# A change to a kernel

A Trainium2 kernel in raw Bass. Each change is traced through the code before it is run; then its result is given, and at the end why.

## The inputs

From the reference program:

~~~python
kernel_name = 'mk_seq_postln_d1_jaxref_r4_0bc02e'
~~~

The reference program's inputs, by name, type and shape:

~~~text
L0_attn_x: float32 [2, 2048, 256]
L0_attn_Wq: float32 [1024, 256]
L0_attn_Wk: float32 [1024, 256]
L0_attn_Wv: float32 [1024, 256]
L0_attn_Wo: float32 [256, 1024]
L0_attn_Wg: float32 [16, 256]
L0_attn_Wb: float32 [16, 256]
L0_attn_cq_w: float32 [1024, 1, 4]
L0_attn_cq_b: float32 [1024]
L0_attn_ck_w: float32 [1024, 1, 4]
L0_attn_ck_b: float32 [1024]
L0_attn_cv_w: float32 [1024, 1, 4]
L0_attn_cv_b: float32 [1024]
L0_ffn_gate_w: float32 [64, 256]
L0_ffn_gate_b: float32 [64]
L0_ffn_w1: float32 [64, 176, 256]
L0_ffn_w2: float32 [64, 256, 176]
L0_ffn_w3: float32 [64, 176, 256]
L0_ffn_ws1: float32 [352, 256]
L0_ffn_ws2: float32 [256, 352]
L0_ffn_ws3: float32 [352, 256]
~~~

## The kernel

This version passes the check below. Parts that the changes do not touch are left out, as marked.

~~~python
from contextlib import ExitStack
import concourse.bass as bass
from concourse import mybir
F32 = mybir.dt.float32
I32 = mybir.dt.int32
ALU = mybir.AluOpType
ACT = mybir.ActivationFunctionType
AX = mybir.AxisListType
NB, T, D = 2, 2048, 256
H, HD = 16, 64
NPAIR = H // 2
NTOK = NB * T
NTILE = NTOK // 128
C = 64
TAPS = 4
SPAN = 256
NSPAN = T // SPAN
NM = NSPAN * NPAIR
NG = NM // 2
SUB = 16
LANE = SUB * C + SUB
UNIT = C // SUB * LANE
REGION = 32 * UNIT
WCOLS = 2 * 3 * 128 + (TAPS + 1) * C
E, K, CAP, I = 64, 6, 128, 176
SI = 2 * I
NSLOT = E * CAP
# ... lines 28 to 35 stand in the diff
    return bass.AP(t, first * row + offset, [[row, count], *[list(d) for d in dims]])
def half(i):
    return (64 * i, 64)
class Memory:
    pass
def gates_phase(nc, a, s):
    sem = s.sem
    with ExitStack() as own:
        def sb(name, cols):
            return own.enter_context(nc.sbuf_tensor(f"gates_{name}", [128, cols], F32))
        def bank(name, banks=1):
            return own.enter_context(nc.psum_tensor(f"gates_{name}", [128, 512 * banks], F32))
        xs = sb("xs", NSPAN * 1024)
        wg = sb("wg", 64)
        z, za, ze = sb("z", 1024), sb("za", 1024), sb("ze", 1024)
        rows, erows = sb("rows", 512), sb("erows", 4 * 130)
        zero = sb("zero", (128 + NTOK) * D // 512)
        ROWS = (128 + NTOK) * D // 128
# ... lines 54 to 60 stand in the diff
        block = own.enter_context(nc.Block())
        @block.sync
        def _(sp):
            sp.dma_start(wg[:, :], a["wg"]).then_inc(w_in, 16)
            for j in range(NSPAN):
                sp.dma_start(xs[:, j * 1024:j * 1024 + 1024], a["xt"][j, :, :]).then_inc(x_in[j], 16)
# ... lines 67 to 72 stand in the diff
                             zero[:, 0:2 * REGION // 128]).then_inc(cleared, 16)
            for part in range(4):
                sp.dma_start(bass.AP(s.acc[1], part * ROWS // 4, [[ROWS, 128], [1, ROWS // 4]]),
# ... lines 76 to 85 stand in the diff
                for hf in range(2):
                    sp.dma_start(bass.AP(s.eg_rows, k * 16 * 1040 + hf * 260, [[520, 32], [65, 4], [1, 65]]),
                                 view(erows, k * 130 + hf * 65, (1, 65))).then_inc(rows_out, 16)
            sp.wait_ge(rows_out, 256)
            sp.wait_ge(cleared, 128)
        @block.tensor
        def _(pe):
            pe.wait_ge(w_in, 16)
            for j in range(NSPAN):
                pe.wait_ge(x_in[j], 16)
                for b in range(NB):
                    for c in range(4):
                        for ch in range(2):
                            for sh in range(2):
                                mm = pe.matmul(view(p_z, b * 512 + (j * 4 + c) * 16, (1, 16), parts=half(sh)),
                                               view(xs, j * 1024 + ch * 512 + b * 256 + c * C, (1, C)),
                                               view(wg, ch * 32 + (sh ^ b) * 16, (1, 16)), start=ch == 0, stop=ch == 1)
                mm.then_inc(logits, 1)
            pe.wait_ge(const_in, 32)
            pe.wait_ge(dve, 7)
            pe.matmul(p_cum[:, :], s.const[:, C_INCL:C_INCL + 128], g, start=True, stop=True).then_inc(sums, 1)
            pe.matmul(p_suf[:, :], s.const[:, C_SUF:C_SUF + 128], g, start=True, stop=True).then_inc(sums, 1)
            for b, blocks in ((0, C_SAME), (1, C_SWAP)):
                pe.matmul(view(p_end, b * 256, (4, NM), (1, 4)), s.const[:, blocks:blocks + 128],
                          view(z, b * 4, (8, NM), (1, 4)), start=True, stop=True).then_inc(sums, 1)
            pe.wait_ge(dve, 8)
            for k in range(4):
                pe.transpose(p_row[:, k * 128:k * 128 + 128], za[:, k * 128:k * 128 + 128],
                             s.const[:, C_ID:C_ID + 128]).then_inc(sums, 1)
        @block.vector
        def _(ve):
# ... lines 117 to 122 left out
            ve.tensor_scalar(za[:, :], z[:, :], -1.0, None, ALU.mult).then_inc(dve, 1)
            ve.wait_ge(dve, 5)
            ve.tensor_tensor(za[:, :], za[:, :], z[:, :], ALU.max).then_inc(dve, 1)
            ve.wait_ge(act, 2)
# ... lines 127 to 134 stand in the diff
            ve.wait_ge(sums, 8)
            ve.tensor_copy(rows[:, :], p_row[:, :]).then_inc(dve, 1)
        @block.scalar
        def _(ac):
            ac.wait_ge(dve, 6)
            ac.activation(ze[:, :], za[:, :], ACT.Exp, scale=-1.0).then_inc(act, 1)
            ac.wait_ge(act, 1)
# ... lines 142 to 154 stand in the diff
            po.memset(zero[:, :], 0.0).then_inc(pool, 1)
            po.memset(s.state[:, :], 0.0).then_inc(pool, 1)
            po.memset(s.carry[:, :], 0.0).then_inc(pool, 1)
            po.memset(s.half_power[:, :], 0.5).then_inc(pool, 1)
# ... lines 159 to 164 stand in the diff
        def sb(name, cols):
            return own.enter_context(nc.sbuf_tensor(f"delta_{name}", [128, cols], F32))
        def two(name, cols):
            return [sb(f"{name}{i}", cols) for i in range(2)]
        def bank(name, banks=1):
            return own.enter_context(nc.psum_tensor(f"delta_{name}", [128, 512 * banks], F32))
        def both(name):
# ... lines 172 to 183 stand in the diff
        xt_in, w_in, r_in, eg_in, kk_out = both("xt_in"), both("w_in"), both("r_in"), both("eg_in"), both("kk_out")
# ... lines 185 to 190 stand in the diff
            sem(f"d_{n}") for n in ("squared", "kv_out", "rt_out", "u_out", "o_done", "xit_out"))
        conv_k, conv_q, gated, masked, norms, recip = (
# ... lines 193 to 200 stand in the diff
        def ring(m):
            return m % 8 * 1024
        def is_macro(m):
            return 0 <= m < NM
        def inverse_macro(t):
            return t - 5
        def chain_step(t, part):
            group, c = (t - 7) // 2, (t - 7) % 2 * 2 + part
            return (group, c) if 0 <= group < NG else None
# ... lines 210 to 212 left out
        @block.sync
        def _(sp):
            def load_rows(m):
# ... lines 216 to 224 stand in the diff
                    sp.wait_ge(gated, m - 1)
                for h in range(2):
                    sp.dma_start(view(eg[e], 0, (260, 2), (1, 260), parts=half(h)),
                                 bass.AP(s.eg_rows, m * 1040 + h * 260,
# ... lines 229 to 239 left out
            def store_kk(m):
# ... lines 241 to 244 left out
                for sh in range(2):
                    sp.dma_start(bass.AP(s.n_scratch[group % 2], (m % 2 * 16 + sh * 8) * UNIT, [[C, C], [UNIT, 8], [1, C]]),
                                 view(kkq, ring(m), (C, 8), (1, C), parts=half(sh))).then_inc(kk_out[group % 2], 16)
            def load_blocks(group):
# ... lines 249 to 251 left out
                sp.dma_start(view(kb, 0, (SUB, SUB), (1, SUB)),
                             bass.AP(s.n_scratch[group % 2], 0, [[LANE, 128], [C, SUB], [1, SUB]])).then_inc(kb_in, 16)
# ... lines 254 to 273 left out
            def store_o(group):
                src, at = o[group % 2], first_pair(group) * 128 * NTOK + group * 2 // NPAIR * SPAN
# ... lines 276 to 278 left out
                for sh in range(2):
                    sp.dma_start(bass.AP(s.ot, at + (sh ^ 1) * 64 * NTOK + T, [[NTOK, 64], [128 * NTOK, 2], [1, SPAN]]),
                                 view(src, 512, (SPAN, 2), (1, SPAN), parts=half(sh))).then_inc(o_out[group % 2], 16)
# ... lines 282 to 285 left out
            for t in range(SLOTS):
# ... lines 287 to 302 left out
                if t % 2 == 0 and 0 <= (t - 4) // 2 < NG:
                    store_inverse((t - 4) // 2)
                    load_inverse(t - 4)
            store_o(NG - 1)
            for i in range(2):
                sp.wait_ge(o_out[i], 48 * NG // 2)
        @block.tensor
# ... lines 310 to 317 stand in the diff
                    if m >= 1:
                        pe.wait_ge(tap_q, m)
                    pe.wait_ge(w_in[e], 16 * (m // 2 + 1))
                    if m % NPAIR == 0:
                        pe.wait_ge(xt_in[m // 8 % 2], 16 * (m // 16 + 1))
                for ch in range(2):
                    mm = pe.matmul(p_j[:, :], w[e][:, (ch * 3 + n) * 128:(ch * 3 + n) * 128 + 128],
                                   xt[m // 8 % 2][:, ch * 512:ch * 512 + 512], start=ch == 0, stop=ch == 1)
                mm.then_inc(done, 1)
            def turn(m):
# ... lines 328 to 330 left out
                pe.wait_ge(conv_k, 3 * m + 3)
# ... lines 332 to 337 left out
                pe.wait_ge(carried, m + 1)
                for c in range(4):
                    for tap in range(TAPS + 1):
                        for b, h in QUADS:
                            token = view(hist[e], 518 + b * 259 + c * C + tap, (1, C), parts=half(h))
                            if tap == TAPS:
                                token = view(const, C_ONES, (1, C), parts=half(h))
                            mm = pe.matmul(view(p_xy, b * 512 + 256 + c * C, (1, C), parts=half(h ^ b)), token,
# ... lines 346 to 351 stand in the diff
                pe.wait_ge(kv_out, m + 1)
                for c in range(4):
                    for b, h in QUADS:
                        at = b * 256 + c * C
                        mm = pe.matmul(view(p_xy, b * 512 + c * 128, (1, 128), parts=half(h ^ b)),
# ... lines 357 to 384 stand in the diff
                    pe.wait_ge(s_out, n)
                if c == 0:
                    pe.wait_ge(gated, group * 2 + 2)
                for q in range(2):
                    for b, h in QUADS:
                        mm = pe.matmul(view(p_c, b * 512 + q * C, (1, C), parts=half(h ^ b)),
                                       view(kqg, ring(group * 2 + q) + b * 256 + c * C, (1, C), parts=half(h)),
                                       view(state, ((pair + q) * 2 + b) * C, (1, C), parts=half(h)), start=True, stop=True)
                mm.then_inc(ks, 1)
# ... lines 394 to 397 left out
                for q in range(2):
                    for b, h in QUADS:
                        mm = pe.matmul(view(p_d, b * 512 + q * 256 + c * C, (1, C), parts=half(h ^ b)),
                                  view(state, ((pair + q) * 2 + b) * C, (1, C), parts=half(h)),
                                  view(kqg, ring(group * 2 + q) + 512 + b * 256 + c * C, (1, C), parts=half(h)),
                                  start=c == 0 and q == 0, stop=False, skip_group_check=True)
                mm.then_inc(qs, 1)
            def chain_solve(group, c):
                n = group * 4 + c
# ... lines 407 to 412 stand in the diff
                            mm = pe.matmul(view(p_c, b * 512 + 128 + q * C, (1, C), parts=half(sh)),
                                           view(kkq, ring(group * 2 + q) + b * 256 + c * C, (1, C), parts=half(sh)),
                                           view(r, (b * 2 + q) * C, (1, C), parts=half(sh)), start=True, stop=True)
                mm.then_inc(tr, 1)
            def chain_update(group, c):
                n = group * 4 + c
                pe.wait_ge(u_out, n + 1)
                if c == 0:
                    pe.wait_ge(kp_out, group * 2 + 2)
                for q in range(2):
                    for b, h in QUADS:
                        mm = pe.matmul(view(p_c, b * 512 + 256 + q * C, (1, C), parts=half(h)),
                                       view(kpv, ring(group * 2 + q) + b * 256 + c * C, (1, C), parts=half(h ^ b)),
                                       view(u, (b * 2 + q) * C, (1, C), parts=half(h ^ b)), start=True, stop=True)
                mm.then_inc(ds, 1)
# ... lines 428 to 430 left out
                for q in range(2):
                    for b in range(NB):
                        for sh in range(2):
                            mm = pe.matmul(view(p_d, b * 512 + q * 256 + c * C, (1, C), parts=half(sh)),
# ... lines 435 to 437 left out
                mm.then_inc(pu, 1)
            for t in range(SLOTS):
                m, before, mi = t, t - 1, inverse_macro(t)
# ... lines 441 to 443 left out
                if is_macro(m):
# ... lines 445 to 447 left out
                if is_macro(mi):
                    inverse_r(mi)
                if one:
# ... lines 451 to 456 stand in the diff
                    chain_state(*two_)
                if is_macro(m):
                    project(m, 1, proj_v)
                if two_:
                    chain_solve(*two_)
                if is_macro(mi):
                    inverse_ry1(mi)
# ... lines 464 to 472 left out
        def _(ve):
            def conv(m, i, tapped, done):
                e = m % 2
                out = view(kq[e], i * 512, (256, 2), (1, 256))
                for tap in (2, 1, 0):
                    if tap == 2:
                        ve.wait_ge(tapped, m + 1)
                        ve.wait_ge(carried, m + 1)
                    else:
                        ve.wait_ge(done, 3 * m + 2 - tap)
                    column = (m % NPAIR * 2 + i) * (TAPS + 1) + tap
                    ve.scalar_tensor_tensor(out, view(hist[e], i * 2 * 518 + tap, (259, 2), (1, 256)),
                                            cw[:, column:column + 1], out, ALU.mult, ALU.add).then_inc(done, 1)
            def gate(m):
                e = m % 2
                ve.wait_ge(eg_in[e], 32 * (m // 2 + 1))
                ve.wait_ge(conv_k, 3 * m + 3)
# ... lines 490 to 492 left out
                ve.tensor_tensor(view(kqg, ring(m), (512, 2), (C, 8), (1, C)), view(kq[e], 0, (512, 2), (C, 8), (1, C)),
                                 view(eg[e], 0, (1, 2), (C + 1, 8), (1, C)), ALU.mult).then_inc(gated, 1)
            def lengths(m):
                ve.wait_ge(squared, m + 1)
                if m >= 1:
                    ve.wait_ge(small, m)
                ve.tensor_reduce(n2[:, :], view(sq, 0, (C, 8), (1, C)), AX.X, ALU.add).then_inc(norms, 1)
            def inverse_lengths(m):
                ve.wait_ge(clipped, m + 1)
                ve.reciprocal(rn[:, :], n2[:, :]).then_inc(recip, 1)
            def mask(m):
                e = m % 2
                ve.wait_ge(prods, m + 1)
                ve.wait_ge(weighted, m + 1)
                if m >= 8:
                    ve.wait_ge(pu, (m // 2 - 3) * 4)
                ve.tensor_tensor(view(kkq, ring(m), (C, 8), (512, 2), (1, C)), view(p_xy, 0, (128, 8), (C, 2), (1, C)),
                                 view(ex[e], 0, (C + 1, 8), (1, 2), (1, C)), ALU.mult).then_inc(masked, 1)
            def substitute(group, rows):
                for row in rows:
                    i, left, at = row + 1, SUB - 1 - row, group * 30 + row * 2
                    if row == 0:
                        ve.wait_ge(kb_in, 16 * (group + 1))
                        ve.wait_ge(xi_set, group + 1)
                    else:
                        ve.wait_ge(subst, at)
                    ve.tensor_tensor(view(outer, 0, (left, i), (1, left)), view(xi, row, (SUB, i), (0, left)),
                                     view(kb, row * SUB + row + 1, (0, i), (1, left)), ALU.mult).then_inc(subst, 1)
# ... lines 521 to 529 stand in the diff
                if c == 0:
                    ve.wait_ge(vp_out, group * 2 + 2)
                ve.tensor_tensor(view(r, 0, (128, 2), (C, 2), (1, C)),
                                 view(kpv, ring(group * 2) + 512 + c * C, (256, 2), (1024, 2), (1, C)),
                                 view(p_c, 0, (512, 2), (C, 2), (1, C)), ALU.subtract).then_inc(r_out, 1)
            def update(group, c):
                n = group * 4 + c
                ve.wait_ge(ds, n + 1)
                ve.wait_ge(sd_out, n + 1)
                ve.tensor_tensor(view(state, first_pair(group) * 128, (C, 2), (128, 2), (1, C)),
                                 view(sd, 0, (128, 2), (C, 2), (1, C)),
                                 view(p_c, 256, (512, 2), (C, 2), (1, C)), ALU.add).then_inc(s_out, 1)
            for t in range(SLOTS):
# ... lines 543 to 576 stand in the diff
        def _(ac):
            def history(m, n, projected, done):
                e = m % 2
                ac.wait_ge(projected, m + 1)
                if n == 0 and m >= 2:
                    ac.wait_ge(conv_k, 3 * (m - 1))
                    ac.wait_ge(saved, m - 1)
# ... lines 584 to 588 left out
                if done is not None:
                    op.then_inc(done, 1)
            def last_tap(m, i, done):
# ... lines 592 to 594 left out
                    ac.wait_ge(gated, m - 1)
                ac.activation(kq[e][:, i * 512:i * 512 + 512], p_j[:, :], ACT.Identity, bias=cw[:, column + 4:column + 5],
# ... lines 597 to 606 stand in the diff
                    ac.wait_ge(norms, m)
                ac.activation(view(sq, 0, (256, 2), (1, 256)), view(p_xy, 0, (512, 2), (1, 256)), ACT.Square).then_inc(squared, 1)
                if m >= 8:
                    ac.wait_ge(ds, (m // 2 - 3) * 4)
                ac.activation(view(kpv, ring(m), (256, 2), (512, 2), (1, 256)),
# ... lines 612 to 618 stand in the diff
            def turn_inverse(group):
                ac.wait_ge(subst, 30 * (group + 1))
                if group >= 1:
                    ac.wait_ge(x_out[(group - 1) % 2], 32 * ((group - 1) // 2 + 1))
                ac.activation(view(xit, 0, (SUB, SUB), (1, SUB)), view(xi, 0, (1, SUB), (SUB, SUB)), ACT.Copy).then_inc(xit_out, 1)
            def output(group):
# ... lines 625 to 627 left out
                ac.activation(view(o[group % 2], 0, (512, 2), (1, 512)), view(p_d, 0, (512, 2), (1, 512)), ACT.Copy,
                              scale=HD ** -0.5).then_inc(o_done, 1)
# ... lines 630 to 637 stand in the diff
                    solved(*one)
                if is_macro(m):
                    last_tap(m, 0, tap_k)
                if is_macro(mi):
# ... lines 642 to 647 stand in the diff
                    history(m, 1, proj_v, hist_v)
                if two_:
# ... lines 650 to 652 left out
                if is_macro(m):
# ... lines 654 to 656 left out
        def _(po):
            def carry_in(m):
# ... lines 659 to 662 left out
                if m >= NPAIR:
                    po.wait_ge(saved, m - NPAIR + 1)
                po.tensor_copy(view(hist[e], 0, (259, 6), (1, 3)),
                               view(carry, m % NPAIR * 18, (3, 6), (1, 3))).then_inc(carried, 1)
# ... lines 667 to 688 stand in the diff
            def factors(m):
                po.wait_ge(recip, m + 1)
                po.tensor_tensor(bp[:, :], s.beta[:, m * 8:m * 8 + 8], rn[:, :], ALU.mult).then_inc(clipped_bp, 1)
                po.tensor_tensor(fk[:, :], s.kd[:, m * 8:m * 8 + 8], rn[:, :], ALU.mult).then_inc(clipped_bp, 1)
            def weight(m):
                e = m % 2
                po.wait_ge(exped, m + 1)
                po.wait_ge(clipped_bp, 2 * m + 1)
                po.tensor_tensor(view(ex[e], 1, (C + 1, 8), (1, C)), view(ex[e], 1, (C + 1, 8), (1, C)),
                                 view(bp, 0, (1, 8), (0, C)), ALU.mult).then_inc(weighted, 1)
            def scale_keys(m):
                po.wait_ge(kv_out, m + 1)
                po.wait_ge(clipped_bp, 2 * m + 2)
                po.tensor_tensor(view(kpv, ring(m), (C, 8), (1, C)), view(kpv, ring(m), (C, 8), (1, C)),
                                 view(fk, 0, (1, 8), (0, C)), ALU.mult).then_inc(kp_out, 1)
            def scale_values(m):
                po.tensor_tensor(root[:, :], n2[:, :], view(s.half_power, 0, (0, 8)), ALU.pow).then_inc(small, 1)
                po.wait_ge(small, m + 1)
                po.tensor_tensor(view(kpv, ring(m) + 512, (C, 8), (1, C)), view(kpv, ring(m) + 512, (C, 8), (1, C)),
                                 view(root, 0, (1, 8), (0, C)), ALU.mult).then_inc(vp_out, 1)
            def decay_state(group, c):
# ... lines 710 to 712 left out
                po.tensor_tensor(view(sd, 0, (128, 2), (C, 2), (1, C)),
                                 view(state, first_pair(group) * 128, (C, 2), (128, 2), (1, C)),
                                 view(s.eg_end, group * 16 + c, (4, 2), (8, 2), (0, C)), ALU.mult).then_inc(sd_out, 1)
            clipped_bp = sem("d_factors")
            for t in range(SLOTS):
                m, before, mi = t, t - 1, inverse_macro(t)
# ... lines 719 to 723 left out
                if is_macro(mi):
                    off_diagonal(mi)
                if is_macro(before):
                    carry_out(before)
                if t % 2 and 0 <= (t - 3) // 2 < NG:
                    group = (t - 3) // 2
# ... lines 730 to 737 stand in the diff
                    clip(before)
                    factors(before)
                    weight(before)
                    scale_keys(before)
                    scale_values(before)
def expert_weights(sp, a, s, e):
    at = e % s.ahead
    sp.dma_start(s.w13[:, at * 704:at * 704 + 704], a["w13"][e, :, :]).then_inc(s.w13_in[at], 16)
    sp.dma_start(s.w2[0:88, at * 512:at * 512 + 512], a["w2"][e, :, :]).then_inc(s.w2_in[at], 16)
def mix_phase(nc, a, s):
    sem = s.sem
    with ExitStack() as own:
        def sb(name, cols, dt=F32):
            return own.enter_context(nc.sbuf_tensor(f"mix_{name}", [128, cols], dt))
# ... lines 752 to 759 left out
        ot, xr, y1, x1t, xz = some(2, "ot", 2048), some(2, "xr", D), some(2, "y1", D), some(2, "x1t", D), some(2, "xz", D)
# ... lines 761 to 768 left out
        wo_in, weights_in, preset = sem("m_wo_in"), sem("m_weights_in"), sem("m_preset")
# ... lines 770 to 773 left out
        y1_out, st_out, mv_out, negmax_out, rsum_out, score_out, biased_out, m8_out, m6_out, rep_out, mask_out = (
            sem(f"m_{n}") for n in ("y1_out", "st_out", "mv_out", "negmax_out", "rsum_out", "score_out", "biased_out",
                                    "m8_out", "m6_out", "rep_out", "mask_out"))
# ... lines 777 to 835 left out
        def _(pe):
            def project(i):
# ... lines 838 to 842 left out
                for p in range(NPAIR):
                    mm = pe.matmul(p_y[i % 2][:, 0:D], ot[i // 2 % 2][:, p * 256 + i % 2 * 128:p * 256 + i % 2 * 128 + 128],
                                   wo[:, p * D:p * D + D], start=p == 0, stop=p == NPAIR - 1)
                mm.then_inc(y_done, 1)
            def route(i):
# ... lines 848 to 852 left out
                for ch in range(2):
                    mm = pe.matmul(p_g[:, 0:E], x1t[i % 2][:, ch * 128:ch * 128 + 128], gw[:, ch * E:ch * E + E],
# ... lines 855 to 864 left out
            def shared_up(i):
                for wt, dst, free, done in ((ws1, p_h1, silu, up1), (ws3, p_h3, h_out, up3)):
                    if i >= 1:
                        pe.wait_ge(free, i)
                    for piece in range(3):
                        for ch in range(2):
                            mm = pe.matmul(dst[:, piece * 128:piece * 128 + 128],
# ... lines 872 to 874 left out
            def shared_down(i):
# ... lines 876 to 878 left out
                for piece in range(3):
                    mm = pe.matmul(p_z[:, 0:D], ht[:, piece * 128:piece * 128 + 128], ws2[:, piece * D:piece * D + D],
                                   start=piece == 0, stop=piece == 2)
                mm.then_inc(down, 1)
            def turn(i):
# ... lines 884 to 886 left out
                for ch in range(2):
                    mm = pe.transpose(p_t[:, ch * 128:ch * 128 + 128], x1[i % 4][:, ch * 128:ch * 128 + 128], ident)
# ... lines 889 to 1041 left out
def expert_phase(nc, a, s):
    sem = s.sem
    with ExitStack() as own:
        def sb(name, cols, dt=F32):
            return own.enter_context(nc.sbuf_tensor(f"expert_{name}", [128, cols], dt))
# ... lines 1047 to 1058 left out
        HALF = I // 2
# ... lines 1060 to 1069 left out
        def _(po):
# ... lines 1071 to 1076 left out
            def add(e):
# ... lines 1078 to 1092 left out
        def _(pe):
            def turn(e):
# ... lines 1095 to 1097 left out
                for ch in range(2):
                    mm = pe.transpose(p_x[e % 2][:, ch * 128:ch * 128 + 128], xb[e % 4][:, ch * 128:ch * 128 + 128], ident)
                mm.then_inc(turned, 1)
            def hidden(e):
                at = e % s.ahead
# ... lines 1103 to 1106 left out
                for piece in range(4):
                    for ch in range(2):
                        mm = pe.matmul(p_h[e % 2][0:HALF, piece * 128:piece * 128 + 128],
# ... lines 1110 to 1112 left out
            def output(e):
                at = e % s.ahead
# ... lines 1115 to 1118 left out
                for piece in range(2):
                    mm = pe.matmul(p_y[e % 2][:, 0:D], ht[e % 2][0:HALF, piece * 128:piece * 128 + 128],
# ... lines 1121 to 1143 left out
        def _(ac):
# ... lines 1145 to 1154 left out
            def weighted(e):
# ... lines 1156 to 1167 left out
def combine_phase(nc, a, s, out):
    sem = s.sem
    with ExitStack() as own:
        def two(name, cols):
            return [own.enter_context(nc.sbuf_tensor(f"combine_{name}{i}", [128, cols], F32)) for i in range(2)]
        first, second, total, res = two("first", 1024), two("second", 1024), two("total", 1024), two("res", 1024)
        st, mv, rstd, shift = two("st", 24), two("mv", 8), two("rstd", 4), two("shift", 4)
        loaded, stored = [sem(f"c_loaded{i}") for i in range(2)], [sem(f"c_stored{i}") for i in range(2)]
        summed, st_out, mv_out, eps, power, mean, shifted, done = (
# ... lines 1177 to 1212 left out
        def _(po):
            for g in range(GROUPS):
# ... lines 1215 to 1221 left out
                po.tensor_scalar(shift[e][:, :], view(mv[e], 0, (2, 4)), -1.0, None, ALU.mult).then_inc(mean, 1)
                po.wait_ge(power, g + 1)
                po.wait_ge(mean, g + 1)
                po.tensor_tensor(shift[e][:, :], shift[e][:, :], rstd[e][:, :], ALU.mult).then_inc(shifted, 1)
        @block.scalar
        def _(ac):
            for g in range(GROUPS):
# ... lines 1229 to 1232 left out
                for k in range(4):
                    ac.activation(res[e][:, k * D:k * D + D], total[e][:, k * D:k * D + D], ACT.Identity,
                                  bias=shift[e][:, k:k + 1], scale=rstd[e][:, k:k + 1]).then_inc(done, 1)
def program(nc, a, out):
    with ExitStack() as ctx:
        s = Memory()
        def sb(name, cols, dt=F32):
            return ctx.enter_context(nc.sbuf_tensor(name, [128, cols], dt))
        def dram(name, shape, dt=F32):
            return nc.dram_tensor(name, shape, dt, kind="Internal")
        s.sem = lambda name: nc.alloc_semaphore(name=name)
        s.const = sb("const", C_END)
        s.minus_half, s.half_power = sb("minus_half", 1), sb("half_power", 1)
        s.g_rows = dram("g_rows", [NM * 1024])
        s.eg_rows = dram("eg_rows", [NM * 1040])
# ... lines 1248 to 1250 left out
        s.x1 = dram("x1", [128 + NTOK, D + E])
        s.tok = dram("slot_tokens", [NSLOT, 1], I32)
        s.acc = [dram(f"acc{i}", [128 + NTOK, D]) for i in range(2)]
# ... lines 1254 to 1260 stand in the diff
            delta_phase(nc, a, s)
        s.ahead = 12
        s.w13, s.w2 = sb("w13", s.ahead * 704), sb("w2", s.ahead * 512)
        s.w13_in = [s.sem(f"w13_in{i}") for i in range(s.ahead)]
        s.w2_in = [s.sem(f"w2_in{i}") for i in range(s.ahead)]
# ... lines 1266 to 1268 left out
def constants():
    import numpy as np
    c = np.zeros((128, C_END), np.float32)
    i, j = np.indices((128, 128))
    same = i // C == j // C
    c[:, C_ID:C_ID + 128] = i == j
    c[:, C_INCL:C_INCL + 128] = same & (i <= j)
    c[:, C_SUF:C_SUF + 128] = same & (i > j)
# ... lines 1277 to 1288 stand in the diff
    from concourse.bass_utils import run_bass_kernel_spmd
    g = {k.removeprefix("L0_"): np.asarray(v) for k, v in inputs.items()}
    f = np.ascontiguousarray
    def in_chunks(m):
        return f(m.T.reshape(2, 128, -1).transpose(1, 0, 2).reshape(128, -1))
    def padded(m, rows):
        return np.concatenate([m, np.zeros((rows - m.shape[0], m.shape[1]), m.dtype)])
    x = g["attn_x"].reshape(NTOK, D)
    xt = x.T.reshape(2, 128, NB, NSPAN, SPAN).transpose(3, 1, 0, 2, 4).reshape(NSPAN, 128, 1024)
    wg = np.stack([np.concatenate([g["attn_Wg"][h::2], g["attn_Wb"][h::2]]) for h in range(2)])
    wg = wg.transpose(2, 0, 1).reshape(2, 128, 32).transpose(1, 0, 2).reshape(128, 64)
    wqkv = np.stack([g[f"attn_W{n}"].reshape(NPAIR, 128, 2, 128) for n in "kvq"])
    wqkv = wqkv.transpose(1, 4, 3, 0, 2).reshape(NPAIR, 128, 768)
    taps = np.concatenate([g["attn_cv_w"][:, 0, :], g["attn_cv_b"][:, None]], 1).reshape(NPAIR, 2, C, TAPS + 1)
    diag = np.zeros((NPAIR, 2, C, TAPS + 1, C), np.float32)
    diag[:, :, np.arange(C), :TAPS, np.arange(C)] = taps[:, :, :, :TAPS].transpose(2, 0, 1, 3)
# ... lines 1305 to 1312 stand in the diff
        "x": f(x),
        "wo": f(g["attn_Wo"].T.reshape(NPAIR, 128, D).transpose(1, 0, 2).reshape(128, NPAIR * D)),
        "gw": in_chunks(g["ffn_gate_w"]),
        "gb": f(g["ffn_gate_b"].reshape(1, E)),
        "ebase": f((NSLOT - np.arange(E, dtype=np.float32)).reshape(1, E)),
        "tokens": f((128 + np.arange(NTOK, dtype=np.int32)).reshape(NTILE, 128).T),
        "unused": f(np.repeat(np.arange(CAP, dtype=np.int32), E).reshape(NSLOT, 1)),
# ... lines 1320 to 1334 left out
~~~

## The check

Each version is built for the chip and then run in the instruction-level simulator with its race detector on. The run must end, and the outputs must be finite and agree with the reference within bounds. A version can fail by a data race, a semaphore race, a deadlock, NaN or inf, wrong values, a read of memory that it has not written, or a refusal by the build. The simulator fills memory that was never written with NaN and refuses most reads of bytes that still belong to an earlier tile.

## Change 1, to the kernel above

~~~diff
--- before.py
+++ after.py
@@ -28,8 +28,8 @@
 EPS = 1e-5
 NEG = -1e30
 BIG = 3e38
-C_ID, C_INCL, C_SUF, C_ONES, C_SAME, C_SWAP, C_MASK, C_OFF, C_EYE, C_STRICT, C_REST, C_END = (
-    0, 128, 256, 384, 512, 640, 768, 832, 896, 1152, 1280, 1408)
+C_ID, C_INCL, C_SUF, C_ONES, C_SAME, C_SWAP, C_OFF, C_EYE, C_STRICT, C_REST, C_END = (
+    0, 128, 256, 384, 512, 640, 768, 832, 1088, 1216, 1344)
 def view(t, offset, *dims, parts=None):
     row = t[:, :].ap[0][0]
     first, count = parts or (0, t.shape[0])
@@ -54,7 +54,7 @@
         p_z, p_cum, p_suf, p_end, p_row = bank("p_z", 2), bank("p_cum"), bank("p_suf"), bank("p_end"), bank("p_row")
         const_in, w_in = sem("g_const_in"), sem("g_w_in")
         x_in = [sem(f"g_x_in{j}") for j in range(NSPAN)]
-        rows_out, cleared = sem("g_rows_out"), sem("g_cleared")
+        rows_out, cleared, args_in = sem("g_rows_out"), sem("g_cleared"), sem("g_args_in")
         logits, sums = sem("g_logits"), sem("g_sums")
         dve, act, pool = sem("g_dve"), sem("g_act"), sem("g_pool")
         g, lb = z[:, 0:512], z[:, 512:1024]
@@ -67,6 +67,10 @@
                 if j == 1:
                     sp.dma_start(s.const[:, :], a["const"]).then_inc(const_in, 16)
                     sp.dma_start(s.cw[:, :], a["cw"]).then_inc(const_in, 16)
+            for i in range(2):
+                sp.dma_start(s.arg_l[i][:, :], a["arg_l"]).then_inc(args_in, 16)
+                sp.dma_start(s.arg_r[i][:, :], a["arg_r"]).then_inc(args_in, 16)
+            sp.wait_ge(args_in, 64)
             sp.wait_ge(pool, 1)
             for i in range(2):
                 sp.dma_start(bass.AP(s.x_scratch[i], 0, [[2 * REGION // 128, 128], [1, 2 * REGION // 128]]),
@@ -76,10 +80,10 @@
                              zero[:, 0:ROWS // 4]).then_inc(cleared, 16)
             sp.dma_start(bass.AP(s.acc[0], 0, [[D, 128], [1, D]]), zero[:, 0:D]).then_inc(cleared, 16)
             sp.dma_start(bass.AP(s.x1, 0, [[D + E, 128], [1, D + E]]), zero[:, 0:D + E]).then_inc(cleared, 16)
-            sp.wait_ge(dve, 12)
+            sp.wait_ge(dve, 11)
             for k in range(4):
                 for hf in range(2):
-                    sp.dma_start(bass.AP(s.g_rows, k * 16 * 1024 + hf * 256, [[512, 32], [64, 4], [1, 64]]),
+                    sp.dma_start(bass.AP(s.g_rows, k * 16 * 1024 + hf * 512, [[1024, 16], [64, 8], [1, 64]]),
                                  view(rows, k * 128 + hf * 64, (1, 64))).then_inc(rows_out, 16)
             sp.wait_ge(act, 7)
             for k in range(4):
@@ -127,8 +131,6 @@
             ve.scalar_tensor_tensor(z[:, :], z[:, :], 0.0, ze[:, :], ALU.min, ALU.subtract).then_inc(dve, 1)
             ve.wait_ge(sums, 1)
             ve.tensor_copy(za[:, 0:512], p_cum[:, :]).then_inc(dve, 1)
-            ve.wait_ge(dve, 8)
-            ve.tensor_scalar(s.minus_g[:, :], za[:, 0:512], -1.0, None, ALU.mult).then_inc(dve, 1)
             ve.wait_ge(sums, 2)
             ve.tensor_tensor(s.kd[:, :], lb, p_suf[:, :], ALU.add).then_inc(dve, 1)
             ve.memset(view(erows, 0, (65, 8)), 1.0).then_inc(dve, 1)
@@ -142,13 +144,13 @@
             ac.activation(ze[:, :], ze[:, :], ACT.Ln, bias=1.0).then_inc(act, 1)
             ac.wait_ge(dve, 7)
             ac.activation(s.beta[:, :], lb, ACT.Exp).then_inc(act, 1)
-            ac.wait_ge(dve, 10)
+            ac.wait_ge(dve, 9)
             ac.activation(s.kd[:, :], s.kd[:, :], ACT.Exp).then_inc(act, 1)
             ac.wait_ge(sums, 4)
             for b in range(NB):
                 ac.activation(view(s.eg_end, b * 4, (8, NM), (1, 4)), view(p_end, b * 256, (4, NM), (1, 4)),
                               ACT.Exp).then_inc(act, 1)
-            ac.wait_ge(dve, 12)
+            ac.wait_ge(dve, 11)
             ac.activation(view(erows, 1, (65, 8), (1, 64)), view(rows, 0, (64, 8), (1, 64)), ACT.Exp).then_inc(act, 1)
         @block.gpsimd
         def _(po):
@@ -159,6 +161,8 @@
             po.memset(s.minus_half[:, :], -0.5).then_inc(pool, 1)
             for ex in s.ex:
                 po.memset(view(ex, 0, (65, 8)), 0.0).then_inc(pool, 1)
+            for t in (s.noff, s.rt):
+                po.memset(t[:, :], 0.0).then_inc(pool, 1)
 def delta_phase(nc, a, s):
     sem = s.sem
     with ExitStack() as own:
@@ -172,12 +176,12 @@
             return [sem(f"d_{name}{i}") for i in range(2)]
         const, cw, carry, state = s.const, s.cw, s.carry, s.state
         xt, w, hist, kq = two("xt", 1024), two("w", WCOLS), two("hist", 6 * 259), two("kq", 1024)
-        rm, eg, ex = two("rm", 512), two("eg", 520), s.ex
+        eg, ex, arg_l, arg_r = two("eg", 520), s.ex, s.arg_l, s.arg_r
         kpv, kkq, kqg = sb("kpv", 8 * 1024), sb("kkq", 8 * 1024), sb("kqg", 8 * 1024)
         sq, n2, root, rn, bp, fk = sb("sq", 512), sb("n2", 8), sb("root", 8), sb("rn", 8), sb("bp", 8), sb("fk", 8)
         kb, xi, xit, outer = sb("kb", 256), sb("xi", 256), sb("xit", 256), sb("outer", C)
         xd = two("xd", 1024)
-        noff, rt, y1, y2 = sb("noff", 512), sb("rt", 512), sb("y1", 512), sb("y2", 512)
+        noff, rt = s.noff, s.rt
         sd, r, u = sb("sd", 256), sb("r", 256), sb("u", 256)
         o = two("o", 1024)
         p_j, p_xy, p_i, p_c, p_d = bank("p_j"), bank("p_xy", 2), bank("p_i"), bank("p_c", 2), bank("p_d", 2)
@@ -185,6 +189,7 @@
         kb_in, x_out, xd_in, o_out = sem("d_kb_in"), both("x_out"), both("xd_in"), both("o_out")
         proj_k, proj_v, proj_q = sem("d_proj_k"), sem("d_proj_v"), sem("d_proj_q")
         turned, prods, ks, qs, tr, ds, pu = (sem(f"d_{n}") for n in ("turned", "prods", "ks", "qs", "tr", "ds", "pu"))
+        arg, first_out = sem("d_arg"), sem("d_first_out")
         rt_done, rx_done, ry1_done, ry2_done = (sem(f"d_pe_{n}") for n in ("r", "rx", "ry1", "ry2"))
         tap_k, tap_q, hist_v, exped = (sem(f"d_{n}") for n in ("tap_k", "tap_q", "hist_v", "exped"))
         squared, kv_out, rt_out, u_out, o_done, xit_out = (
@@ -193,8 +198,8 @@
             sem(f"d_{n}") for n in ("conv_k", "conv_q", "gated", "masked", "norms", "recip"))
         subst, y1_out, y2_out, tt_out, r_out, s_out = (
             sem(f"d_{n}") for n in ("subst", "y1_out", "y2_out", "tt_out", "r_out", "s_out"))
-        carried, saved, arg, weighted, noff_out, kp_out, vp_out, sd_out, xi_set, clipped, small = (
-            sem(f"d_{n}") for n in ("carried", "saved", "arg", "weighted", "noff_out", "kp_out", "vp_out", "sd_out",
+        carried, saved, weighted, noff_out, kp_out, vp_out, sd_out, xi_set, clipped, small = (
+            sem(f"d_{n}") for n in ("carried", "saved", "weighted", "noff_out", "kp_out", "vp_out", "sd_out",
                                     "xi_set", "clipped", "small"))
         QUADS = [(b, h) for b in range(NB) for h in range(2)]
         SLOTS = NM + 7
@@ -216,9 +221,11 @@
                 e = m % 2
                 if m >= 2:
                     sp.wait_ge(exped, m - 1)
-                for hf in range(2):
-                    sp.dma_start(view(rm[e], 0, (256, 2), (1, 256), parts=half(hf)),
-                                 bass.AP(s.g_rows, m * 1024 + hf * 256, [[0, 64], [512, 2], [1, 256]])).then_inc(r_in[e], 16)
+                for sh in range(2):
+                    sp.dma_start(view(arg_l[e], sh * C, (1, C), parts=(64 + sh * 8, 8)),
+                                 bass.AP(s.g_rows, m * 1024 + sh * 512, [[C, 8], [1, C]])).then_inc(r_in[e], 16)
+                sp.dma_start(view(arg_r[e], 0, (1, 512), parts=(80, 2)),
+                             bass.AP(s.g_rows, m * 1024, [[512, 2], [1, 512]])).then_inc(r_in[e], 16)
             def load_decays(m):
                 e = m % 2
                 if m >= 2:
@@ -310,8 +317,10 @@
         def _(pe):
             def project(m, n, done):
                 e = m % 2
-                if n == 1:
-                    pe.wait_ge(tap_k, m + 1)
+                if n == 1 and m == 0:
+                    pe.wait_ge(tap_k, 1)
+                if n == 1 and m >= 1:
+                    pe.wait_ge(exped, m)
                 if n == 2:
                     pe.wait_ge(hist_v, m + 1)
                 if n == 0:
@@ -346,6 +355,15 @@
                                            view(w[e], 768 + tap * C, (1, C), parts=half(h)),
                                            start=tap == 0, stop=tap == TAPS)
                 mm.then_inc(turned, 1)
+            def exponents(m):
+                e = m % 2
+                pe.wait_ge(r_in[e], 48 * (m // 2 + 1))
+                if m + 1 < NM:
+                    pe.wait_ge(tap_k, m + 2)
+                else:
+                    pe.wait_ge(tap_q, NM)
+                pe.matmul(p_j[:, :], view(arg_l[e], 0, (1, 128), parts=(0, 82)), view(arg_r[e], 0, (1, 512), parts=(0, 82)),
+                          start=True, stop=True).then_inc(arg, 1)
             def products(m):
                 e = m % 2
                 pe.wait_ge(conv_q, 3 * m + 3)
@@ -357,28 +375,28 @@
                                        view(kq[e], at, (1, C), parts=half(h)),
                                        view(kq[e], at, (512, 2), (1, C), parts=half(h)), start=True, stop=True)
                 mm.then_inc(prods, 1)
-            def by_unit(lhs, l_at, rhs, r_at, done):
+            def by_unit(lhs, rhs, at, first, count, done):
                 for g in range(8):
                     for sh in range(2):
-                        mm = pe.matmul(view(p_i, g * C, (1, C), parts=half(sh)),
-                                       view(lhs, l_at + g * C, (1, C), parts=half(sh)),
-                                       view(rhs, r_at + g * C, (1, C), parts=half(sh)), start=True, stop=True)
+                        mm = pe.matmul(view(p_i, g * C + first, (1, count), parts=half(sh)),
+                                       view(lhs, g * C, (1, C), parts=half(sh)),
+                                       view(rhs, at + g * C + first, (1, count), parts=half(sh)), start=True, stop=True)
                 mm.then_inc(done, 1)
             def inverse_r(m):
                 if m >= 1:
                     pe.wait_ge(tt_out, m)
                 pe.wait_ge(noff_out, m + 1)
                 pe.wait_ge(xd_in[m % 2], 64 * (m // 2 + 1))
-                by_unit(noff, 0, xd[m % 2], 512, rt_done)
+                by_unit(noff, xd[m % 2], 512, 0, 48, rt_done)
             def inverse_rx(m):
                 pe.wait_ge(rt_out, m + 1)
-                by_unit(rt, 0, xd[m % 2], 0, rx_done)
+                by_unit(rt, xd[m % 2], 0, 16, 48, rx_done)
             def inverse_ry1(m):
                 pe.wait_ge(y1_out, m + 1)
-                by_unit(rt, 0, y1, 0, ry1_done)
+                by_unit(rt, kkq, ring(m), 32, 32, ry1_done)
             def inverse_ry2(m):
                 pe.wait_ge(y2_out, m + 1)
-                by_unit(rt, 0, y2, 0, ry2_done)
+                by_unit(rt, kkq, ring(m), 48, 16, ry2_done)
             def chain_state(group, c):
                 n, pair = group * 4 + c, first_pair(group)
                 if n >= 1:
@@ -407,6 +425,7 @@
                 pe.wait_ge(r_out, n + 1)
                 if c == 0:
                     pe.wait_ge(tt_out, group * 2 + 2)
+                    pe.wait_ge(first_out, group * 2 + 2)
                 for q in range(2):
                     for b in range(NB):
                         for sh in range(2):
@@ -451,6 +470,7 @@
                     chain_update(*one)
                 if is_macro(before):
                     turn(before)
+                    exponents(before)
                 if is_macro(mi):
                     inverse_rx(mi)
                 if two_:
@@ -521,9 +541,11 @@
                     ve.wait_ge(subst, at + 1)
                     ve.tensor_tensor(view(xi, row + 1, (SUB, i), (1, left)), view(xi, row + 1, (SUB, i), (1, left)),
                                      view(outer, 0, (left, i), (1, left)), ALU.subtract).then_inc(subst, 1)
-            def horner(m, product, out, done):
+            def horner(m, product, first, done):
+                dims = (C, 8), (1, C - first)
                 ve.wait_ge(product, m + 1)
-                ve.tensor_tensor(out, xd[m % 2][:, 0:512], p_i[:, :], ALU.subtract).then_inc(done, 1)
+                ve.tensor_tensor(view(kkq, ring(m) + first, *dims), view(xd[m % 2], first, *dims), view(p_i, first, *dims),
+                                 ALU.subtract).then_inc(done, 1)
             def residual(group, c):
                 n = group * 4 + c
                 ve.wait_ge(ks, n + 1)
@@ -543,34 +565,41 @@
                 m, before, mi = t, t - 1, inverse_macro(t)
                 one, two_ = chain_step(t, 0), chain_step(t, 1)
                 subst_group = (t - 3) // 2
+                odd, even = t % 2 == 1 and 0 <= subst_group < NG, t % 2 == 0 and 0 <= subst_group < NG
                 if is_macro(mi - 1):
-                    horner(mi - 1, ry2_done, kkq[:, ring(mi - 1):ring(mi - 1) + 512], tt_out)
+                    horner(mi - 1, ry2_done, 48, tt_out)
                 if one:
                     residual(*one)
                 if is_macro(before):
                     conv(before, 1, tap_q, conv_q)
+                if even:
+                    substitute(subst_group, range(6, 8))
                 if one:
                     update(*one)
-                if t % 2 == 0 and 0 <= subst_group < NG:
-                    substitute(subst_group, range(8, SUB - 1))
                 if is_macro(before):
                     gate(before)
+                if even:
+                    substitute(subst_group, range(8, 12))
+                if is_macro(m):
+                    conv(m, 0, tap_k, conv_k)
                 if is_macro(mi):
-                    horner(mi, rx_done, y1[:, :], y1_out)
+                    horner(mi, rx_done, 16, y1_out)
                 if two_:
                     residual(*two_)
                 if is_macro(before):
                     lengths(before)
-                if is_macro(m):
-                    conv(m, 0, tap_k, conv_k)
+                if even:
+                    substitute(subst_group, range(12, SUB - 1))
+                if odd:
+                    substitute(subst_group, range(0, 3))
                 if is_macro(before):
                     inverse_lengths(before)
-                if t % 2 and 0 <= subst_group < NG:
-                    substitute(subst_group, range(0, 8))
+                if is_macro(mi):
+                    horner(mi, ry1_done, 32, y2_out)
                 if two_:
                     update(*two_)
-                if is_macro(mi):
-                    horner(mi, ry1_done, y2[:, :], y2_out)
+                if odd:
+                    substitute(subst_group, range(3, 6))
                 if is_macro(before):
                     mask(before)
         @block.scalar
@@ -597,10 +626,10 @@
                               scale=cw[:, column + 3:column + 4]).then_inc(done, 1)
             def decay(m):
                 e = m % 2
-                ac.wait_ge(arg, 2 * m + 2)
+                ac.wait_ge(arg, m + 1)
                 if m >= 2:
                     ac.wait_ge(masked, m - 1)
-                ac.activation(view(ex[e], 1, (C + 1, 8), (1, C)), view(rm[e], 0, (C, 8), (1, C)), ACT.Exp).then_inc(exped, 1)
+                ac.activation(view(ex[e], 1, (C + 1, 8), (1, C)), view(p_j, 0, (C, 8), (1, C)), ACT.Exp).then_inc(exped, 1)
             def keys_values(m):
                 ac.wait_ge(turned, m + 1)
                 if m >= 1:
@@ -612,7 +641,9 @@
                               view(p_xy, 0, (512, 2), (256, 2), (1, 256)), ACT.Copy).then_inc(kv_out, 1)
             def turned_r(m):
                 ac.wait_ge(rt_done, m + 1)
-                ac.activation(rt[:, :], p_i[:, :], ACT.Copy).then_inc(rt_out, 1)
+                ac.activation(view(rt, 0, (C, 8), (1, 48)), view(p_i, 0, (C, 8), (1, 48)), ACT.Copy).then_inc(rt_out, 1)
+                ac.activation(view(kkq, ring(m), (C, 8), (1, SUB)), view(xd[m % 2], 0, (C, 8), (1, SUB)),
+                              ACT.Copy).then_inc(first_out, 1)
             def solved(group, c):
                 ac.wait_ge(tr, group * 4 + c + 1)
                 ac.activation(view(u, 0, (128, 2), (1, 128)), view(p_c, 128, (512, 2), (1, 128)), ACT.Copy).then_inc(u_out, 1)
@@ -630,8 +661,6 @@
             for t in range(SLOTS):
                 m, before, mi = t, t - 1, inverse_macro(t)
                 one, two_ = chain_step(t, 0), chain_step(t, 1)
-                if is_macro(before):
-                    decay(before)
                 if is_macro(m):
                     history(m, 0, proj_k, None)
                 if one:
@@ -642,6 +671,7 @@
                     turned_r(mi)
                 if is_macro(before):
                     keys_values(before)
+                    decay(before)
                 if t % 2 == 0 and 0 <= (t - 4) // 2 < NG:
                     turn_inverse((t - 4) // 2)
                 if is_macro(m):
@@ -667,22 +697,15 @@
             def carry_out(m):
                 po.wait_ge(tap_q, m + 1)
                 po.wait_ge(hist_v, m + 1)
+                po.wait_ge(carried, m + 1)
                 po.tensor_copy(view(carry, m % NPAIR * 18, (3, 6), (1, 3)),
                                view(hist[m % 2], 256, (259, 6), (1, 3))).then_inc(saved, 1)
-            def exponents(m):
-                e = m % 2
-                po.wait_ge(r_in[e], 32 * (m // 2 + 1))
-                po.tensor_tensor(view(rm[e], 0, (C, 8), (1, C)), view(rm[e], 0, (C, 8), (1, C)),
-                                 view(const, C_MASK, (0, 8), (1, C)), ALU.add).then_inc(arg, 1)
-                po.wait_ge(arg, 2 * m + 1)
-                po.tensor_tensor(view(rm[e], 0, (C, 8), (1, C)), view(rm[e], 0, (C, 8), (1, C)),
-                                 view(s.minus_g, m * 8, (1, 8), (0, C)), ALU.add).then_inc(arg, 1)
             def off_diagonal(m):
                 po.wait_ge(masked, m + 1)
                 if m >= 1:
                     po.wait_ge(rt_done, m)
-                po.tensor_tensor(view(noff, 0, (C, 8), (1, C)), view(kkq, ring(m), (C, 8), (1, C)),
-                                 view(const, C_OFF, (0, 8), (1, C)), ALU.mult).then_inc(noff_out, 1)
+                po.tensor_tensor(view(noff, SUB, (C, 8), (1, 48)), view(kkq, ring(m) + SUB, (C, 8), (1, 48)),
+                                 view(const, C_OFF + SUB, (0, 8), (1, 48)), ALU.mult).then_inc(noff_out, 1)
             def clip(m):
                 po.wait_ge(norms, m + 1)
                 po.tensor_scalar(n2[:, :], n2[:, :], 1e-24, None, ALU.max).then_inc(clipped, 1)
@@ -730,8 +753,6 @@
                     if group >= 1:
                         po.wait_ge(x_out[(group - 1) % 2], 32 * ((group - 1) // 2 + 1))
                     po.tensor_copy(xi[:, :], const[:, C_EYE:C_EYE + SUB * SUB]).then_inc(xi_set, 1)
-                if is_macro(m):
-                    exponents(m)
                 if two_:
                     decay_state(*two_)
                 if is_macro(before):
@@ -1254,7 +1275,8 @@
         with nc.cleanup_on_exit(), ExitStack() as attention:
             def asb(name, cols):
                 return attention.enter_context(nc.sbuf_tensor(name, [128, cols], F32))
-            s.minus_g, s.beta, s.kd, s.eg_end = (asb(n, 512) for n in ("minus_g", "beta", "kd", "eg_end"))
+            s.beta, s.kd, s.eg_end, s.noff, s.rt = (asb(n, 512) for n in ("beta", "kd", "eg_end", "noff", "rt"))
+            s.arg_l, s.arg_r = [asb(f"arg_l{i}", 128) for i in range(2)], [asb(f"arg_r{i}", 512) for i in range(2)]
             s.cw, s.state, s.carry = asb("cw", NPAIR * 2 * (TAPS + 1)), asb("state", 1024), asb("carry", NPAIR * 18)
             s.ex = [asb(f"ex{i}", 520) for i in range(2)]
             gates_phase(nc, a, s)
@@ -1277,12 +1299,23 @@
     c[:, C_ONES:C_ONES + 128] = 1
     c[:, C_SAME:C_SAME + 128] = same
     c[:, C_SWAP:C_SWAP + 128] = ~same
-    c[:, C_MASK:C_MASK + C] = np.where(i[:, :C] % C <= j[:, :C], 0, NEG)
     c[:, C_OFF:C_OFF + C] = i[:, :C] % C // SUB != j[:, :C] // SUB
     c[:, C_EYE:C_EYE + SUB * SUB] = np.eye(SUB).reshape(-1)
     c[:, C_STRICT:C_STRICT + 128] = i < j
     c[:, C_REST:C_REST + 128] = i >= j
     return c
+def exponent_operands():
+    import numpy as np
+    left, right = np.zeros((128, 128), np.float32), np.zeros((128, 512), np.float32)
+    key, query = np.indices((C, C))
+    for n in range(8):
+        right[0:C, n * C:n * C + C] = np.where(key <= query, 0, NEG)
+        for sh in range(2):
+            right[64 + sh * 8 + n, n * C:n * C + C] = -1
+    for sh in range(2):
+        left[0:C, sh * C:sh * C + C] = np.eye(C)
+        left[80 + sh, sh * C:sh * C + C] = 1
+    return left, right
 def kernel(**inputs):
     import numpy as np
     import concourse.bacc as bacc
@@ -1305,8 +1338,11 @@
     diag[:, :, 0, TAPS, :] = taps[:, :, :, TAPS]
     cw = np.stack([np.concatenate([g[f"attn_c{n}_w"][:, 0, :], g[f"attn_c{n}_b"][:, None]], 1)
                    .reshape(NPAIR, 128, TAPS + 1) for n in "kq"])
+    left, right = exponent_operands()
     arrays = {
         "const": constants(),
+        "arg_l": left,
+        "arg_r": right,
         "xt": f(xt),
         "wg": f(wg),
         "wqkv": f(np.concatenate([wqkv, diag.reshape(NPAIR, 128, 320)], 2)),
~~~

### Trace

1. Hunks in order.
- Constants: `C_MASK` removed, later offsets shift by 64, `C_END` is 1344.
- Gates: `args_in`; four DMAs fill `arg_l` and `arg_r`; `dve` waits 12 become 11; `g_rows` store pattern; `minus_g` operation removed; ACT wait 10 becomes 9; memsets of `noff` and `rt`.
- Delta buffers: `rm`, `y1`, `y2` removed, `first_out` added, `arg` moved to PE.
- SP: `load_rows` makes three DMAs, 48 per macro.
- PE: `project` waits; new `exponents` into `p_j`; `by_unit` with column ranges; `chain_solve` waits for `first_out`.
- DVE: `horner` writes into `kkq`; new slot order.
- ACT: `decay` reads `p_j` and moves; `turned_r` copies 48 columns and adds a copy to `kkq`.
- Pool: `carry_out` wait, `exponents` removed, `off_diagonal` narrowed.
- Host: persistent tiles and `exponent_operands`.

2. Gate counts. The `z` result is `dve` 7, the `za` copy 8, `kd` 9, the `erows` memset 10, the `rows` copy 11. PE waits 8 for the transposes, ACT waits 9 for `kd` and 11 for `rows`, SP waits 11. The removed `ve.wait_ge(dve, 8)` served only the removed operation: `kd` reads `lb`, which PE's `dve` 7 wait and `sums` 2 cover.

3. Do the rows land where they are read? The transposed partition r of block k is macro k*16+r//8, unit r%8. The old address is m*1024 + b*512 + hf*256 + c*64. The new one is m*1024 + hf*512 + unit*64. `load_rows` takes eight rows of 64 at m*1024+sh*512 into partitions 64+sh*8, columns sh*64, and two rows of 512 into partitions 80 and 81. Reader and writer agree.

4. Is the product the right exponent? For output (sh*64+key, n*64+query), rows 0..63 give the mask, row 64+sh*8+n gives -G(key), row 80+sh gives G(query). The other half's rows of `left` are zero in these columns, written by the initial DMA. Partitions 0..81 are all written, and the output is 512 fp32, one bank. The masked value near -1e30 gives Exp 0; the zero products stay finite. This equals the old mask plus row plus `minus_g`.

5. Operand buffers. `r_in[e]` reaches 48 for m=0, 96 for m=2; the wait is `48 * (m // 2 + 1)`. The reload for m=2 waits `exped` 1, and decay(0) follows `arg` 1, the end of the matmul that read the operands. The initial writes are closed by `sp.wait_ge(args_in, 64)`.

6. Does `exponents` destroy a projection in `p_j`? At t=1, exponents(0) waits `tap_k` 2, so ACT has finished with K of macro 1. V of macro 1 waits `exped` 1, after decay(0) read the bank. At t=20 the numbers are `tap_k` 21, `arg` 20, `exped` 20. At t=NM=64 there is no new K, and exponents(63) waits `tap_q` 64. At m=0 V waits `tap_k` 1. PE and ACT never hold this bank together.

7. Can the moved decay deadlock? ACT in slot t does K history, solved(one), last_tap K, turned_r, keys_values, decay, then turn_inverse and V history. PE does chain_state one, K, chain_solve one, inverse_r, chain_update one, turn, exponents, inverse_rx, chain_state two, V. Exponents needs `tap_k` t+1, already issued earlier on ACT. V needs decay(t-1), which needs only exponents and `masked` t-2. No cycle on these edges.

8. `turn_inverse` at even t needs `subst` 30*(group+1), whose rows 12..14 now come late in that same DVE slot. Before them DVE needs rx (PE, after `rt_out`), ks of step two (after update one), and `squared`. ACT issued turned_r, solved(one) and keys_values before turn_inverse. Step two's `solved` is not needed for residual two. The ranges 0-3, 3-6, 6-8, 8-12, 12-15 run in order with no gap. Ry1's horner before update(two) also holds: PE gets to ry1 after V and chain_solve two, and V needs decay(t-1), which is ahead of turn_inverse. V history does not gate PE before ry1.

9. Inverse algebra with partial columns. Off-diagonal blocks have key block below query block, so columns 0..15 of `noff` are zero, as its memset leaves them. Key blocks 0..2 feed result columns 0..47 of `rt`; columns 48..63 stay zero. RX is nonzero only from column 16. The recurrence Y = X - RY is exact for block 0 at once, block 1 after the first horner, block 2 after the second, block 3 after the third. The starts 16, 32, 48 match, and each `p_i` column read was written by the latest product.

10. Does the early write into `kkq` hit readers of N? Pool's read of it ends before `noff_out`, which PE awaits. The stored blocks feed `kb`, the substitution and then `xd`, so `xd_in` lies behind `kk_out` as far as the chain shows; the wait lines in `load_blocks` are left out. ACT writes only after `rt_done`, DVE after `rx_done`. ACT's columns 0..15 and DVE's 16..63 are disjoint. PE's reads start at 32, then 48, behind `y1_out` and `y2_out`.

11. `p_i` and `rt` reuse: rx waits `rt_out`, ry1 waits `y1_out`, ry2 waits `y2_out`, the next r waits `tt_out`. The next `rt` write follows `rt_done`, hence all ry2 reads. Sixteen columns of `kkq` come from ACT; chain_solve of group 0 waits `first_out` 2 and `tt_out` 2 before reading.

12. Is `xd` reloaded while ACT's new copy reads it? rx needs only `rt_out`, which does not cover that copy. At even t, `load_inverse(t - 4)` follows `store_inverse`, which moves `xit` from turn_inverse, issued on ACT after turned_r(t-5). The Trainium skill's PSUM page states that ScalarE's queue is strict FIFO. The wait inside `store_inverse` is left out, but its source is `xit`. With that wait the reload of the same slot is behind the copy.

13. Space and rest. Delta loses `rm` 1024, `y1`/`y2` 1024 and `minus_g` 512 columns and gains 1280 for operands, a net fall; gates grows by about 7 KiB in a phase of roughly 60 KiB own tiles. Bank counts do not change. The extra `carried` wait names an operation that precedes it. The Pool reads and writes stay in SBUF.

14. Forecast. Rows, exponents, columns and counts agree, and no cycle appears. The riskiest new access is ACT's copy from `xd`, closed by the ordering through `xit_out` on the same ACT queue; the wait for it is not printed. A pass is expected, with a data race there the main residual.

Verdict before the run: it passes the check (chance of passing: 82 in 100).

### Result

The version passed the check. It also gave the right result on a Trainium2 chip.

## Why change 1 passed

A near version failed with a data race:

~~~text
RaceCondition: Single-core race (core 0)
WRITE(carry) without proper synchronization with prior op READ(carry) which is Pool instruction #14, but this WRITE is only synchronized with Pool instructions through #13.
Prior Instruction I-27888 :  PL TensorCopy out=[dt.float32@delta_hist0_set:[[1554, 128], [259, 6], [1, 3]]] in=[dt.float32@carry_set:[[144, 128], [1, 18]]]  update:S[d_carried]++1
Current Instruction I-27892 :  PL TensorCopy wait:S[d_hist_v]>=1 out=[dt.float32@carry_set:[[144, 128], [1, 18]]] in=[dt.float32@delta_hist0_set+256:[[1554, 128], [259, 6], [1, 3]]]  update:S[d_saved]++1
~~~

From that version to this one:

~~~diff
--- before.py
+++ after.py
@@ -698,4 +698,5 @@
                 po.wait_ge(tap_q, m + 1)
                 po.wait_ge(hist_v, m + 1)
+                po.wait_ge(carried, m + 1)
                 po.tensor_copy(view(carry, m % NPAIR * 18, (3, 6), (1, 3)),
                                view(hist[m % 2], 256, (259, 6), (1, 3))).then_inc(saved, 1)
~~~

The weak place is Pool's own pair on `carry`. `carry_in(0)` reads columns 0 to 17 and raises `carried`. `carry_out(0)` overwrites them. The near version waited there only for `tap_q` and `hist_v`, both from ACT, and neither brings back completion of Pool's read. The message names this pair: the READ is Pool instruction #14, and the WRITE is synchronized only through #13. `po.wait_ge(carried, m + 1)` waits on that read's own increment and closes it.

The earlier kernel had no such wait. There `exponents(m)` did `po.wait_ge(arg, 2 * m + 1)` on Pool's own increment, likely issued after `carry_in(m)`, whose call is left out. In that order the wait covered the read; change 1 removed it with the block. For m >= 1, `po.wait_ge(small, m + 1)` in `scale_values(m - 1)` likely still covers it, which fits a report at m = 0.

The rule applied is the message's: program order on Pool does not order a read before a later write. The Trainium skill's GPSIMD page says consecutive Pool instructions are no barrier between cores. Both operands start at partition 0, so each core overwrites only what it read itself. Harm on a chip is unlikely without the wait (not run).

The moved `p_j` use holds through `exped` and `tap_k`.

The trace in hindsight. Steps 5, 6, 10 and 11 carry the forecast: the recounted `r_in`, `tap_k`, `arg`, `exped`, `first_out` and `tt_out` values hold. Step 13 passes over the decisive line with "The extra `carried` wait names an operation that precedes it"; true, but it does not ask why the line was added. Step 1 notes that Pool's `exponents` is removed, yet no step lists the self-wait on `arg` that went with it. Step 10 rests partly on the left-out waits of `load_blocks`, and step 12 on the left-out wait of `store_inverse`. The pass settles both doubts for the simulator's detector. The chip run gave the right result, which alone does not prove those orderings.

To carry over. When a change removes a block of Pool instructions, list that block's waits on Pool's own semaphores and check which later Pool overwrite relied on them for the completion of an earlier Pool read, the first iteration above all.
